# A change to a kernel

A Trainium2 kernel in raw Bass. Each change is traced through the code before it is run; then its result is given, and at the end why.

## The inputs

From the reference program:

~~~python
kernel_name = 'mk_gnn_resnorm_d2_gnn_r8_a1c2d4'
~~~

The reference program's inputs, by name, type and shape:

~~~text
x: float32 [6250, 128]
src: int32 [106250]
dst: int32 [106250]
edge_attr_128: float32 [106250, 128]
L0_gnn_W: float32 [256, 384]
L0_gnn_b: float32 [256]
L0_gnn_gamma: float32 [256]
L0_gnn_beta: float32 [256]
L1_gnn_W1: float32 [128, 64]
L1_gnn_b1: float32 [64]
L1_gnn_W2: float32 [64, 128]
L1_gnn_b2: float32 [128]
L1_gnn_gamma: float32 [128]
L1_gnn_beta: float32 [128]
~~~

## The kernel

This version passes the check below. Parts that the changes do not touch are left out, as marked.

~~~python
from contextlib import ExitStack
import concourse.bass as bass
from concourse import mybir
ALU = mybir.AluOpType
ACT = mybir.ActivationFunctionType
AX_X = mybir.AxisListType.X
F32 = mybir.dt.float32
BF16 = mybir.dt.bfloat16
I32 = mybir.dt.int32
I16 = mybir.dt.int16
F16 = mybir.dt.float16
PE_ENGINE = mybir.EngineType.PE
DVE_ENGINE = mybir.EngineType.DVE
P = 128
N_NODES, N_EDGES, H = 6250, 106250, 128
Z = 2 * H
BLOCKS = -(-N_NODES // P)
ROWS = BLOCKS * P
LAST = N_NODES - (BLOCKS - 1) * P
T_IN = N_EDGES // P
TAIL = N_EDGES - P * T_IN
T_ALL = T_IN + 1
G_IN = 10
N_GROUPS_IN = T_IN // G_IN
G = 8
# ... lines 26 to 31 stand in the diff
ALPHA = 0.2
INVALID = 127 * P
def wait(eng, semaphore, value):
    if not isinstance(value, int) or value > 0:
        eng.wait_ge(semaphore, value)
def settle(eng, turns):
    eng.sem_inc(turns, 1)
def groups(eng, front, back, n, slots, lag=1):
    def turn(g, s, use):
        if not isinstance(g, int) or g < n:
            front(g, s, use)
        if back is not None and not (isinstance(g, int) and g < lag):
            back(g - lag, (s - lag) % slots, use if s >= lag else use - 1)
    for g in range(2 * slots):
        turn(g, g % slots, g // slots + 1)
    with eng.Fori(2, n // slots) as it:
        for s in range(slots):
            turn(slots * it + s, s, it + 1)
    if back is not None:
        for g in range(n, n + lag):
            turn(g, g % slots, g // slots + 1)
def build(nc, x, src, dst, edge, W, bias, gamma0, beta0, W1, b1, W2, b2, gamma1, beta1, out):
    ctx = ExitStack()
    with ctx:
        def sb(name, shape, dt):
# ... lines 57 to 68 stand in the diff
        ones = sb("ones", [P, P], F32)
        tri = sb("tri", [P, P], F32)
        iota1 = sb("iota1", [P, P], F32)
        iota1b = sb("iota1b", [P, P], BF16)
        iota1h = sb("iota1h", [P, P], F16)
        iota_t = sb("iota_t", [P, SLOTS], F16)
        row0 = sb("row0", [P, P], F32)
        blk_row = sb("blk_row", [1, 2, P * 7], I32)
        srcloc = sb("srcloc", [P, SLOTS], F32)
        l1_loc = sb("l1_loc", [P, SLOTS], F32)
        l1_idx = sb("l1_idx", [P, SLOTS], I32)
        weT = sb("weT", [P, Z], F32)
        stat = sb("stat", [P, 16], F32)
        bn_s = stat[:, 0:2]
        bn_t = stat[:, 2:4]
        ARENA = 39000
        arena = sb("arena", [P, ARENA], F32)
        cursor = [0]
        def fresh(at=0):
            cursor[0] = at
        def tmp(shape, dt):
            n = 1
            for s in shape:
                n *= s
            words = n if dt in (F32, I32) else -(-n // 2)
            v = arena[:, cursor[0]:cursor[0] + words]
            cursor[0] += words
            assert cursor[0] <= ARENA, cursor[0]
            if dt != F32:
                v = v.bitcast(dt)
                if dt in (BF16, I16, F16):
                    v = v[:, 0:n]
            if len(shape) == 2:
                v = v.rearrange("p (a b) -> p a b", a=shape[0])
            elif len(shape) == 3:
                v = v.rearrange("p (a b c) -> p a b c", a=shape[0], b=shape[1])
            return v
        psum = ctx.enter_context(nc.psum_tensor("psum", [P, 8, 512], F32))
        def bank(i):
            return psum[:, i, :]
        src_i = tmp([T_ALL], I32)
        dst_i = tmp([T_ALL], I32)
        loc1 = tmp([T_ALL], F32)
        row_i = tmp([T_ALL], I32)
        lane_f = tmp([T_ALL], F32)
        tile_f = tmp([T_ALL], F32)
        v_a = tmp([T_ALL], F32)
        v_b = tmp([T_ALL], F32)
# ... lines 117 to 123 stand in the diff
                work[n] for n in ("tiles", "tend", "tstart", "tcmp", "blkf", "blki", "tnum"))
            def vector(dve):
                def after(ins):
                    after.n += 1
                    ins.then_inc(s["chain"], 1)
                    dve.wait_ge(s["chain"], after.n)
                after.n = 0
                for b in range(BLOCKS):
                    if b >= 4:
                        dve.wait_ge(s["counted"], b - 3)
                    if scalar_counts:
                        nc.vector.tensor_scalar(h_ring[:, b % 4, :], hi, float(b), None, ALU.is_equal).then_inc(s["hot"], 1)
                    else:
                        nc.vector.tensor_scalar(h_ring[:, b % 4, :], hi, float(b), None, ALU.is_equal, ALU.add,
                                                accum_out=cnt[:, b:b + 1]).then_inc(s["counted"], 1)
                dve.wait_ge(s["tot"], 1)
                total, before = bank(7)[:, 0:BLOCKS], bank(7)[:, 64:64 + BLOCKS]
                after(nc.vector.tensor_scalar(tnum, total, 127.0, None, ALU.add))
                after(nc.vector.tensor_scalar(tnum, tnum, 7, None, ALU.logical_shift_right))
                after(nc.vector.tensor_copy(tiles, tnum))
                after(nc.vector.tensor_tensor_scan(tend, tiles, tiles, 0.0, ALU.add, ALU.bypass))
# ... lines 145 to 150 stand in the diff
                dve.wait_ge(s["chain"], after.n)
                after(nc.vector.tensor_reduce(blkf, tcmp, op=ALU.add, axis=AX_X))
                after(nc.vector.tensor_scalar(blkf, blkf, float(BLOCKS - 1), None, ALU.min))
                nc.vector.tensor_copy(blki, blkf).then_inc(s["blk"], 1)
                nc.vector.memset(pos, 0.0).then_inc(s["pick"], 1)
                for b in range(BLOCKS):
                    if b >= 4:
                        dve.wait_ge(s["pick"], b - 2)
                    nc.vector.tensor_scalar(h_ring[:, b % 4, :], hi, float(b), None, ALU.is_equal).then_inc(s["hot2"], 1)
                    scan = psum[:, 2 * (b % 2):2 * (b % 2) + 2, :].rearrange("p a b -> p (a b)")[:, 0:T_ALL]
                    dve.wait_ge(s["hot2"], b + 1)
                    if b >= 2:
                        dve.wait_ge(s["pick"], b)
                    nc.vector.tensor_tensor_scan(scan, h_ring[:, b % 4, :], h_ring[:, b % 4, :], offs[:, b:b + 1],
                                                 ALU.add, ALU.bypass).then_inc(s["scan"], 1)
                    dve.wait_ge(s["scan"], b + 1)
                    dve.wait_ge(s["pick"], b + 1)
                    nc.vector.copy_predicated(pos, h_ring[:, b % 4, :].bitcast(I16), scan).then_inc(s["pick"], 1)
                dve.wait_ge(s["pick"], BLOCKS + 1)
            def scalar(act):
                for b in range(BLOCKS):
# ... lines 172 to 174 left out
                    nc.scalar.activation(work["junk"][:, b % 2, :], h_ring[:, b % 4, :], ACT.Copy,
                                         accum_out=cnt[:, b:b + 1]).then_inc(s["counted"], 1)
            def tensor(pe):
                pe.wait_ge(s["counted"], BLOCKS)
                nc.tensor.matmul(bank(7)[:, 0:BLOCKS], ones[:], cnt, start=True, stop=True)
                nc.tensor.matmul(bank(7)[:, 64:64 + BLOCKS], tri[:], cnt, start=True, stop=True).then_inc(s["tot"], 1)
# ... lines 181 to 187 left out
        def place_work(junk):
            w = dict(tiles=tmp([BLOCKS], F32), tend=tmp([BLOCKS], F32), tstart=tmp([BLOCKS], F32),
                     tcmp=tmp([7, BLOCKS], F32), blkf=tmp([7], F32), blki=tmp([7], I32), tnum=tmp([BLOCKS], I32),
                     tile_id=tmp([7], F32))
            if junk:
                w["junk"] = tmp([2, T_ALL], BF16)
            return w
        fresh(EARLY)
        w_sb = tmp([2, 3 * H], F32)
        wabT = tmp([2 * Z], F32)
        bias_bc = tmp([Z], F32)
        xT = tmp([2, P], F32)
        a_f = tmp([4, Z], F32)
        b_f = tmp([4, Z], F32)
        hi = tmp([T_ALL], F32)
        hi_i = tmp([T_ALL], I32)
        pos = tmp([T_ALL], F32)
        pos_i = tmp([T_ALL], I32)
        h_ring = tmp([4, T_ALL + 1], BF16)[:, :, 0:T_ALL]
# ... lines 207 to 225 stand in the diff
                sp.wait_ge(s_ci, 3)
                for ids, col in ((src, src_i), (dst, dst_i)):
                    sp.dma_start(col[:, 0:T_IN], ids[0:P * T_IN].rearrange("(p t) -> p t", p=P)).then_inc(s_load, 16)
                    sp.dma_start(col[0:TAIL, T_IN:T_ALL], ids[P * T_IN:N_EDGES].rearrange("(p t) -> p t", t=1)).then_inc(s_load, 16)
                sp.dma_start(w_sb, W.rearrange("(h p) k -> p h k", p=P)).then_inc(s_w, 16)
# ... lines 231 to 242 stand in the diff
                nc.gpsimd.memset(dst_i[:, T_IN:T_ALL], INVALID).then_inc(s_ci, 1)
                nc.gpsimd.memset(x_sb[:, BLOCKS - 1, :], 0.0).then_inc(s_ci, 1)
                nc.gpsimd.memset(zeros, 0.0).then_inc(s_zero, 1)
# ... lines 246 to 266 stand in the diff
                        nc.gpsimd.tensor_tensor(a, a, aparts[:, b, 0, :], ALU.subtract).then_inc(s_r1, 1)
                    if b >= 1:
# ... lines 269 to 274 stand in the diff
                act.wait_ge(s_wt, 1)
                nc.scalar.activation(wabT, bank(4), ACT.Copy).then_inc(s_we, 1)
                nc.scalar.activation(weT[:], bank(5)[:, 0:Z], ACT.Copy).then_inc(s_we, 1)
                def xt(b):
                    act.wait_ge(s_xt, b + 1)
                    if b >= 2:
                        act.wait_ge(s_ab, b - 1)
                    nc.scalar.activation(xT[:, b % 2, :], bank(6)[:, 0:P], ACT.Copy).then_inc(s_xe, 1)
                xt(0)
                for b in range(BLOCKS + 1):
                    if b + 1 < BLOCKS:
                        xt(b + 1)
                    if b < BLOCKS:
                        act.wait_ge(s_ab, b + 1)
                        nc.scalar.activation(aparts[:, b, 0, :], bank(4 + b % 2)[:, 0:Z], ACT.Copy).then_inc(s_ac, 1)
                        if b >= 4:
                            act.wait_ge(s_sp, b - 3)
                            act.wait_ge(s_bst[b % 4], 16 * (b // 4))
# ... lines 293 to 302 left out
            def _(dve):
                n = [0]
                def after(ins):
                    n[0] += 1
                    ins.then_inc(s_kc, 1)
                    dve.wait_ge(s_kc, n[0])
                dve.wait_ge(s_load, 64)
                after(nc.vector.tensor_scalar(hi_i, src_i, 7, None, ALU.logical_shift_right))
                after(nc.vector.tensor_copy(hi, hi_i))
                after(nc.vector.tensor_scalar(pos_i, src_i, P - 1, None, ALU.bitwise_and))
                dve.wait_ge(s_const, N_CONST)
                pv(dve)
                after(nc.vector.tensor_scalar(loc1, pos_i, 1.0, None, ALU.add))
                after(nc.vector.tensor_copy(pos_i, pos))
                after(nc.vector.tensor_scalar(hi_i, pos_i, P - 1, None, ALU.bitwise_and))
                after(nc.vector.tensor_scalar(pos_i, pos_i, 7, None, ALU.logical_shift_right))
                after(nc.vector.tensor_copy(hi, pos_i))
                after(nc.vector.scalar_tensor_tensor(pos, hi_i, float(SLOTS), hi, ALU.mult, ALU.add))
                after(nc.vector.tensor_copy(row_i, pos))
            @block.tensor
            def _(pe):
                pe.wait_ge(s_w, 32)
                pe.wait_ge(s_const, N_CONST)
# ... lines 326 to 329 left out
                last.then_inc(s_wt, 1)
                pt(pe)
                pe.wait_ge(s_x, 32)
                pe.wait_ge(s_we, 2)
                def transpose(b):
                    if b >= 1:
                        pe.wait_ge(s_xe, b)
                    nc.tensor.transpose(bank(6)[:, 0:P], x_sb[:, b, :], ident[:]).then_inc(s_xt, 1)
                transpose(0)
                for b in range(BLOCKS):
                    if b + 1 < BLOCKS:
                        transpose(b + 1)
                    pe.wait_ge(s_xe, b + 1)
                    if b >= 2:
                        pe.wait_ge(s_bc, b - 1)
                    nc.tensor.matmul(bank(4 + b % 2), xT[:, b % 2, :], wabT, start=True, stop=False)
                    nc.tensor.matmul(bank(4 + b % 2)[:, 0:Z], row0[:], bias_bc, start=False, stop=True).then_inc(s_ab, 1)
        fresh(EARLY)
# ... lines 348 to 360 stand in the diff
        l_a = tmp([SLOTS], F32)
        l_b = tmp([SLOTS], I32)
        l_c = tmp([SLOTS], I32)
        assert cursor[0] <= APARTS_AT, (cursor[0], APARTS_AT)
        s_kc2, s_const2 = sem("key_chain2"), sem("const2")
        pv2, _, pt2, ps2 = place_steps("bydst", hi2, pos2, cnt2, offs2, h_ring2, pwork2, False)
        s_el = [sem(f"edges_loaded{i}") for i in range(2)]
        s_er = [sem(f"rows_ready{i}") for i in range(2)]
        s_es = [sem(f"rows_scattered{i}") for i in range(2)]
        s_tl, s_tr, s_ts = sem("tail_loaded"), sem("tail_ready"), sem("tail_scattered")
# ... lines 371 to 377 stand in the diff
                sp.dma_start(t_buf[0:TAIL, 0:H], edge[P * T_IN:N_EDGES, :]).then_inc(s_tl, 16)
                def load(g, s):
                    sp.dma_start(e_buf[:, s, :, 0:H], edge_in[:, bass.ds(g * G_IN, G_IN), :]).then_inc(s_el[s], 16)
                load(0, 0)
                load(1, 1)
                with sp.Fori(1, N_GROUPS_IN // 2) as it:
                    for s in range(2):
                        sp.wait_ge(s_es[s], it * (16 * G_IN))
                        settle(sp, s_sp_turn)
                        load(2 * it + s, s)
                sp.wait_ge(s_es[0], (N_GROUPS_IN // 2) * 16 * G_IN)
                load(N_GROUPS_IN - 1, 0)
                ps2(sp, 1)
            @block.scalar
            def _(act):
                def fill(g, s):
                    cols = bass.ds(g * G_IN, G_IN)
                    nc.scalar.activation(e_buf[:, s, :, H:H + 1].bitcast(I32).rearrange("p g a -> p (g a)"), dst_i[:, cols], ACT.Copy).then_inc(s_er[s], 1)
                    nc.scalar.activation(e_buf[:, s, :, H + 1:H + 2].rearrange("p g a -> p (g a)"), loc1[:, cols], ACT.Copy).then_inc(s_er[s], 1)
                    nc.scalar.activation(e_idx[:, s, :], row_i[:, cols], ACT.Copy).then_inc(s_er[s], 1)
                nc.scalar.activation(t_buf[:, H:H + 1].bitcast(I32), dst_i[:, T_IN:T_ALL], ACT.Copy).then_inc(s_tr, 1)
                nc.scalar.activation(t_buf[:, H + 1:H + 2], loc1[:, T_IN:T_ALL], ACT.Copy).then_inc(s_tr, 1)
                fill(0, 0)
                fill(1, 1)
                with act.Fori(1, N_GROUPS_IN // 2) as it:
                    for s in range(2):
                        act.wait_ge(s_es[s], it * (16 * G_IN))
                        fill(2 * it + s, s)
# ... lines 406 to 408 left out
            def _(pool):
                nc.gpsimd.iota(pwork2["tile_id"], [[1, 7]], base=0, channel_multiplier=7, allow_small_or_imprecise_dtypes=True).then_inc(s_const2, 1)
                def scatter(it1, s):
# ... lines 412 to 414 left out
                    for k in range(G_IN):
                        nc.gpsimd.indirect_dma_start(rec_rows, bass.IndirectOffsetOnAxis(e_idx[:, s, k:k + 1], 0),
# ... lines 417 to 419 left out
                nc.gpsimd.indirect_dma_start(rec_rows, bass.IndirectOffsetOnAxis(row_i[0:TAIL, T_IN:T_ALL], 0),
                                             t_buf[0:TAIL, :], None).then_inc(s_ts, 16)
                with pool.Fori(0, N_GROUPS_IN // 2) as it:
                    for s in range(2):
                        scatter(it + 1, s)
# ... lines 425 to 429 left out
            def _(dve):
                n = [0]
                def after(ins):
                    n[0] += 1
                    ins.then_inc(s_kc2, 1)
                    dve.wait_ge(s_kc2, n[0])
# ... lines 436 to 440 left out
                after(nc.vector.tensor_scalar(pos_j2, pos_i2, P - 1, None, ALU.bitwise_and))
                after(nc.vector.tensor_scalar(lane_f, pos_j2, 1.0, None, ALU.add))
                after(nc.vector.tensor_scalar(pos_i2, pos_i2, 7, None, ALU.logical_shift_right))
                after(nc.vector.tensor_copy(tile_f, pos_i2))
                after(nc.vector.tensor_scalar(hi2[:, T_IN:T_ALL], hi2[:, T_IN:T_ALL], 64.0, 4096.0, ALU.is_ge, ALU.mult))
                after(nc.vector.tensor_tensor(tile_f[:, T_IN:T_ALL], tile_f[:, T_IN:T_ALL], hi2[:, T_IN:T_ALL], ALU.add))
                after(nc.vector.tensor_scalar(pos_i2, src_i, 2, None, ALU.logical_shift_right))
                after(nc.vector.tensor_copy(v_a, pos_i2))
                after(nc.vector.tensor_scalar(pos_i2, src_i, 3, None, ALU.bitwise_and))
                after(nc.vector.tensor_scalar(pos_j2, dst_i, P - 1, None, ALU.bitwise_and))
                after(nc.vector.tensor_scalar(pos2, pos_i2, 256.0, 1.0, ALU.mult, ALU.add))
                after(nc.vector.tensor_tensor(v_b, pos2, pos_j2, ALU.add))
                def hots(t, s, used):
                    if used is not None:
                        dve.wait_ge(s_list, used)
                    col = bass.ds(t, 1)
                    nc.vector.tensor_scalar(hot_tile[:, s, :], iota_t[:], tile_f[:, col], None, ALU.is_equal)
                    for k, v in enumerate((v_a, v_b)):
# ... lines 459 to 469 stand in the diff
                after(nc.vector.tensor_copy(l_b.rearrange("p (a n) -> p a n", a=2), both[:, 2:4, :]))
                after(nc.vector.tensor_scalar(l_c, l_b, 255, None, ALU.bitwise_and))
                after(nc.vector.tensor_copy(l1_loc[:], l_c))
                after(nc.vector.tensor_scalar(l_c, l_b, 8, None, ALU.logical_shift_right))
                after(nc.vector.scalar_tensor_tensor(l1_idx[:], l_a, 4.0, l_c, ALU.mult, ALU.add))
            @block.tensor
            def _(pe):
                pt2(pe)
                def product(t1, s, start, stop):
                    pe.wait_ge(s_hot, t1)
                    for k in range(2):
                        for h in range(2):
                            last = nc.tensor.matmul(bank(4 + 2 * k + h)[:, 0:HALF], hot_lane[:, s, k, :],
# ... lines 483 to 493 stand in the diff
        rec = tmp([YS, YG, REC], F32)
        bg = tmp([YS, YG, Z], F32)
        zb = tmp([YS, YG, Z], F32)
        hot = tmp([YS, YG, P], BF16)
        hotT = tmp([YS, YG, P], BF16)
        eT = tmp([YS, YG, P], F32)
        acc = tmp([2, 2 * Z], F32)
        assert cursor[0] <= APARTS_AT, (cursor[0], APARTS_AT)
        s_rl = [sem(f"rec_loaded{i}") for i in range(YS)]
        s_bg = [sem(f"b_gathered{i}") for i in range(YS)]
        s_zs = [sem(f"z_stored{i}") for i in range(YS)]
        s_oh, s_oht, s_ohe, s_et, s_ee = sem("hot"), sem("hot_transposed"), sem("hotT_copied"), sem("e_transposed"), sem("eT_copied")
        s_zp, s_za, s_sq, s_acc, s_accz, s_sl = sem("z_product"), sem("z_added"), sem("z_squared"), sem("squares_added"), sem("z_accumulated"), sem("srcloc_copied")
        s_fin, s_fc, s_gb = sem("sums_done"), sem("stat_chain"), sem("gamma_loaded")
        acc_z = bank(7)
        sums = bank(0)
        with nc.Block() as block:
            @block.sync
            def _(sp):
# ... lines 513 to 515 left out
                def load(g, s, use):
# ... lines 517 to 521 left out
                    sp.dma_start(rec[:, s, :, :], rec_d[:, bass.ds(g * YG, YG), :]).then_inc(s_rl[s], 16)
                groups(sp, load, None, Y_GROUPS, YS)
            @block.gpsimd
            def _(pool):
                def gather(g, s, use):
# ... lines 527 to 529 left out
                    for k in range(YG):
                        nc.gpsimd.indirect_dma_start(bg[:, s, k, :], None, b_tab,
                                                     bass.IndirectOffsetOnAxis(rec[:, s, k, H:H + 1].bitcast(I32), 0)).then_inc(s_bg[s], 16)
# ... lines 533 to 536 left out
            def _(dve):
                def hots(g, s, use):
                    wait(dve, s_rl[s], use * 16)
                    wait(dve, s_oht, g - 3)
                    for k in range(YG):
                        last = nc.vector.tensor_scalar(hot[:, s, k, :], iota1b[:], rec[:, s, k, H + 1:H + 2], None, ALU.is_equal)
                    last.then_inc(s_oh, 1)
                def add(g, s, use):
                    wait(dve, s_bg[s], use * (16 * YG))
                    wait(dve, s_zs[s], (use - 1) * 16)
                    for q in range(2):
                        wait(dve, s_zp, 2 * g + (q + 1))
                        nc.vector.tensor_tensor(zb[:, s, 2 * q:2 * q + 2, :].rearrange("p a z -> p (a z)"), bank(3 + q % 2),
                                                bg[:, s, 2 * q:2 * q + 2, :].rearrange("p a z -> p (a z)"), ALU.add).then_inc(s_za, 1)
# ... lines 551 to 554 left out
                        nc.vector.tensor_tensor(acc_z, zb[:, s, 2 * q:2 * q + 2, :].rearrange("p a z -> p (a z)"), acc_z, ALU.add).then_inc(s_accz, 1)
                def accumulate(n, b):
                    wait(dve, s_sq, n + 1)
                    wait(dve, s_acc, n + 1)
                    nc.vector.tensor_tensor(acc[:, 0, :], bank(5 + b), acc[:, 0, :], ALU.add).then_inc(s_acc, 1)
                nc.vector.memset(acc[:, 0, :], 0.0).then_inc(s_acc, 1)
                nc.vector.memset(acc_z, 0.0).then_inc(s_accz, 1)
                groups(dve, hots, add, Y_GROUPS, YS, lag=2)
# ... lines 563 to 566 left out
                def after(ins):
                    n[0] += 1
                    ins.then_inc(s_fc, 1)
                    dve.wait_ge(s_fc, n[0])
# ... lines 571 to 573 left out
                after(nc.vector.tensor_scalar(mean, sums[:, 0:2], 1.0 / N_EDGES, None, ALU.mult))
                after(nc.vector.tensor_scalar(ex2, sums[:, 2:4], 1.0 / N_EDGES, None, ALU.mult))
                after(nc.vector.tensor_tensor(var, mean, mean, ALU.mult))
                after(nc.vector.tensor_tensor(var, ex2, var, ALU.subtract))
                after(nc.vector.tensor_scalar(var, var, 0.0, BN_EPS, ALU.max, ALU.add))
                dve.wait_ge(s_fin, 2)
                after(nc.vector.reciprocal(ex2, var))
                after(nc.vector.tensor_tensor(bn_s, ex2, stat[:, 4:6], ALU.mult))
                after(nc.vector.tensor_tensor(mean, mean, bn_s, ALU.mult))
                after(nc.vector.tensor_tensor(bn_t, stat[:, 6:8], mean, ALU.subtract))
                after(nc.vector.tensor_scalar(stat[:, 4:5], bn_s[:, 0:1], -1.0, None, ALU.mult))
                after(nc.vector.tensor_scalar(stat[:, 5:6], bn_t[:, 0:1], -1.0, None, ALU.mult))
            @block.scalar
            def _(act):
                def copies(g, s, use):
                    wait(act, s_rl[s], use * 16)
                    nc.scalar.activation(srcloc[:, bass.ds(g * YG, YG)], rec[:, s, :, H + 1:H + 2].rearrange("p g a -> p (g a)"), ACT.Copy).then_inc(s_sl, 1)
# ... lines 591 to 595 left out
                def square(g, s, use):
# ... lines 597 to 600 left out
                    act.dma_start(z_d[:, bass.ds(g * YG, YG), :], zb[:, s, :, :]).then_inc(s_zs[s], 16)
# ... lines 602 to 607 left out
            def _(pe):
# ... lines 609 to 619 left out
                def product(g, s, use):
                    _, blocks = nc.values_load_multi_w_load_instructions(
                        blk_row[0:1, 0, bass.ds(g * YG, YG)], engines=[PE_ENGINE], min_val=0, max_val=BLOCKS - 1,
                        skip_runtime_bounds_check_because="the ids are clamped when made")
                    wait(pe, s_ohe, g + 1)
                    wait(pe, s_ee, g + 1)
                    for q in range(2):
                        wait(pe, s_za, 2 * g + (q - 1))
                        for a in range(2):
                            k = 2 * q + a
                            zp = bank(3 + q % 2)[:, a * Z:(a + 1) * Z]
                            nc.tensor.matmul(zp, eT[:, s, k, :], weT[:], start=True, stop=False)
                            for part in range(3):
                                rhs = aparts[:, bass.ds(blocks[k], 1), part, :].rearrange("p a z -> p (a z)")
                                last = nc.tensor.matmul(zp, hotT[:, s, k, :], rhs, start=False, stop=(part == 2))
                        last.then_inc(s_zp, 1)
                groups(pe, transposes, product, Y_GROUPS, YS)
# ... lines 637 to 639 left out
                for h in range(2):
                    for col, which in ((h, 1), (2 + h, 0)):
                        for a in range(2):
                            last = nc.tensor.matmul(sums[:, col:col + 1], acc[:, which, a * Z + h * H:a * Z + (h + 1) * H], ones[:, 0:1],
# ... lines 644 to 646 left out
        fresh()
# ... lines 648 to 656 left out
        s_zl = [sem(f"z_loaded{i}") for i in range(2)]
        (s_hf, s_zt, s_ex, s_va, s_cl, s_lg, s_sig, s_spl, s_msgT, s_mt, s_mc, s_sc, s_fl) = (
            sem(n) for n in ("hot32", "z_transposed", "exps", "v_scaled", "exps_held", "logs", "sigmoid",
                             "softplus", "messageT", "message_transposed", "message_copied", "segment_product", "segment_added"))
        def halves(eng, step, lag):
            for m in range(12):
                step(m, m % 4, m // 4)
            with eng.Fori(3, N_HALVES // 4) as it:
                for j in range(4):
                    step(4 * it + j, j, it)
            for m in range(N_HALVES, N_HALVES + lag):
                step(m, m % 4, m // 4)
        def there(n):
            return not isinstance(n, int) or 0 <= n < N_HALVES
        with nc.Block() as block:
            @block.sync
            def _(sp):
                def load(g, s, use):
                    wait(sp, s_zt, 2 * g - 2)
                    settle(sp, s_sp_turn)
                    sp.dma_start(zl[:, s, :, :], z_d[:, bass.ds(g * G, G), :]).then_inc(s_zl[s], 16)
                groups(sp, load, None, N_GROUPS, 2)
            @block.tensor
            def _(pe):
                def step(m, j, it):
                    if there(m):
                        h, s = j % 2, j // 2
                        wait(pe, s_zl[s], it * 16 + 16)
# ... lines 685 to 707 left out
                halves(pe, step, AT_SUM)
            @block.scalar
            def _(act):
                def step(m, j, it):
# ... lines 712 to 729 left out
                halves(act, step, AT_LOG)
            @block.gpsimd
            def _(pool):
                def step(m, j, it):
                    n, h, r = m - AT_MULT, (j - AT_MULT) % 2, (j - AT_MULT) % 4
                    if there(n):
# ... lines 736 to 738 left out
                        nc.gpsimd.tensor_tensor(mT[:, h, :], spl[:, h, :], sig[:, r, :], ALU.mult).then_inc(s_msgT, 1)
                halves(pool, step, AT_MULT)
            @block.vector
            def _(dve):
                def step(m, j, it):
# ... lines 744 to 755 left out
                    if there(n):
                        _, blocks = nc.values_load_multi_w_load_instructions(
                            blk_row[0:1, 0, bass.ds(n * 4, 4)], engines=[DVE_ENGINE], min_val=0, max_val=BLOCKS - 1,
                            skip_runtime_bounds_check_because="the ids are clamped when made")
                        wait(dve, s_sc, n + 1)
                        for k in range(4):
                            wait(dve, s_fl, 4 * n + (k - 1) + 2)
                            dest = agg[:, k % 2, bass.ds(blocks[k], 1), :].rearrange("p a f -> p (a f)")
                            nc.vector.tensor_tensor(dest, bank(SUMS)[:, k * P:(k + 1) * P], dest, ALU.add).then_inc(s_fl, 1)
# ... lines 765 to 769 left out
                    if there(n):
                        wait(dve, s_sc, n - 3)
                        for k in range(4):
                            col = srcloc[:, n * 4 + k:n * 4 + k + 1] if isinstance(n, int) else srcloc[:, bass.ds(n * 4 + k, 1)]
                            last = nc.vector.tensor_scalar(hotf[:, r, k, :], iota1[:], col, None, ALU.is_equal)
# ... lines 775 to 777 left out
                halves(dve, step, AT_ADD)
# ... lines 779 to 781 left out
        s_n, s_nq, s_xs = sem("norm0_chain"), sem("norm0_root"), sem("x1_stored")
        def bc(v):
            return v.unsqueeze(2).broadcast_to([P, BLOCKS, H])
        def layernorm(after, root, y, scr, eps):
            mean, var, rs = red[:, 0, :], red[:, 1, :], red[:, 2, :]
            after(nc.vector.tensor_reduce(mean, y, op=ALU.add, axis=AX_X))
            after(nc.vector.tensor_scalar(mean, mean, 1.0 / H, None, ALU.mult))
            after(nc.vector.tensor_tensor(y, y, bc(mean), ALU.subtract))
            after(nc.vector.tensor_tensor(scr, y, y, ALU.mult))
            after(nc.vector.tensor_reduce(var, scr, op=ALU.add, axis=AX_X))
            after(nc.vector.tensor_scalar(var, var, 1.0 / H, eps, ALU.mult, ALU.add))
            root()
            after(nc.vector.reciprocal(rs, var))
            after(nc.vector.tensor_tensor(y, y, bc(rs), ALU.mult))
        with nc.Block() as block:
            @block.vector
            def _(dve):
                n = [0]
                def after(ins):
                    n[0] += 1
                    ins.then_inc(s_n, 1)
                    dve.wait_ge(s_n, n[0])
# ... lines 804 to 807 left out
                after(nc.vector.tensor_tensor(y, y, agg[:, 1, :, :], ALU.add))
                after(nc.vector.scalar_tensor_tensor(fl(y), fl(x_sb[:]), 2.0, fl(y), ALU.mult, ALU.add))
# ... lines 810 to 822 left out
        x1_at = cursor[0] - 8 * BLOCKS - BLOCKS * (H + 1)
        fresh()
        xg = tmp([2, G, H + 1], F32)
        hotg = tmp([2, G, P], F32)
        gi = tmp([2, G], I32)
        gl = tmp([2, G], F32)
        agg1 = tmp([2, BLOCKS, H + 1], F32)
        assert cursor[0] <= x1_at, (cursor[0], x1_at)
        s_xg = [sem(f"x1_gathered{i}") for i in range(2)]
        s_gi, s_hg, s_sg, s_fg = sem("list_columns"), sem("hot_by_dst"), sem("average_product"), sem("average_added")
        with nc.Block() as block:
            @block.scalar
            def _(act):
                def columns(g, s, use):
                    wait(act, s_xg[s], (use - 1) * (16 * G))
                    wait(act, s_hg, g - 1)
                    nc.scalar.activation(gi[:, s, :], l1_idx[:, bass.ds(g * G, G)], ACT.Copy).then_inc(s_gi, 1)
                    nc.scalar.activation(gl[:, s, :], l1_loc[:, bass.ds(g * G, G)], ACT.Copy).then_inc(s_gi, 1)
                groups(act, columns, None, N_GROUPS, 2)
            @block.gpsimd
            def _(pool):
                def gather(g, s, use):
# ... lines 845 to 847 left out
                    for k in range(G):
                        nc.gpsimd.indirect_dma_start(xg[:, s, k, :], None, x1_tab, bass.IndirectOffsetOnAxis(gi[:, s, k:k + 1], 0)).then_inc(s_xg[s], 16)
                groups(pool, gather, None, N_GROUPS, 2)
            @block.tensor
            def _(pe):
                def product(g, s, use):
                    wait(pe, s_hg, g + 1)
                    wait(pe, s_xg[s], use * (16 * G))
                    for q in range(4):
                        wait(pe, s_fg, 8 * g - 16 + 2 * q + 4)
                        for a in range(2):
                            last = nc.tensor.matmul(bank(4 * s + q)[:, a * 256:a * 256 + H + 1], hotg[:, s, 2 * q + a, :], xg[:, s, 2 * q + a, :],
                                                    start=True, stop=True)
                        last.then_inc(s_sg, 1)
                groups(pe, product, None, N_GROUPS, 2)
            @block.vector
            def _(dve):
                def hots(g, s, use):
                    wait(dve, s_gi, 2 * g + 2)
                    wait(dve, s_sg, 4 * g - 4)
                    for k in range(G):
                        last = nc.vector.tensor_scalar(hotg[:, s, k, :], iota1[:], gl[:, s, k:k + 1], None, ALU.is_equal)
                    last.then_inc(s_hg, 1)
                def add(g, s, use):
                    _, blocks = nc.values_load_multi_w_load_instructions(
                        blk_row[0:1, 1, bass.ds(g * G, G)], engines=[DVE_ENGINE], min_val=0, max_val=BLOCKS - 1,
                        skip_runtime_bounds_check_because="the ids are clamped when made")
                    for q in range(4):
                        wait(dve, s_sg, 4 * g + (q + 1))
                        for a in range(2):
                            k = 2 * q + a
                            wait(dve, s_fg, 8 * g + (k + 1))
                            dest = agg1[:, a, bass.ds(blocks[k], 1), :].rearrange("p a f -> p (a f)")
                            nc.vector.tensor_tensor(dest, bank(4 * s + q)[:, a * 256:a * 256 + H + 1], dest, ALU.add).then_inc(s_fg, 1)
                nc.vector.memset(agg1[:, 0, :, :], 0.0).then_inc(s_fg, 1)
                nc.vector.memset(agg1[:, 1, :, :], 0.0).then_inc(s_fg, 1)
                groups(dve, hots, add, N_GROUPS, 2)
# ... lines 885 to 891 left out
        assert cursor[0] <= x1_at
        s_wl, s_t1, s_t1c, s_m1, s_m1c, s_m2, s_m2c = (sem(n) for n in (
            "w12_loaded", "x1_transposed", "x1T_copied", "mlp1", "mlp1_relu", "mlp2", "mlp2_copied"))
        s_f, s_fq, s_fc2, s_out = sem("finish_chain"), sem("finish_asked"), sem("finish_root"), sem("out_stored")
        CH = [(b, min(4, BLOCKS - b)) for b in range(0, BLOCKS, 4)]
        with nc.Block() as block:
            @block.sync
            def _(sp):
# ... lines 900 to 903 left out
                for i, v in enumerate((b2, gamma1, beta1)):
                    sp.dma_start(bc3[:, i, :], v.rearrange("(a n) -> a n", a=1).broadcast_to([P, H])).then_inc(s_wl, 16)
                sp.wait_ge(s_fq, 5)
                sp.dma_start(out[0:(BLOCKS - 1) * P, :].rearrange("(b p) f -> p b f", p=P), enh[:, 0:BLOCKS - 1, :]).then_inc(s_out, 16)
                sp.dma_start(out[(BLOCKS - 1) * P:N_NODES, :], enh[0:LAST, BLOCKS - 1, :]).then_inc(s_out, 16)
# ... lines 909 to 954 left out
            def _(dve):
                n = [0]
                def after(ins):
                    n[0] += 1
                    ins.then_inc(s_f, 1)
                    dve.wait_ge(s_f, n[0])
# ... lines 961 to 967 left out
                after(nc.vector.tensor_tensor(sm, sm, sc, ALU.add))
                after(nc.vector.tensor_scalar(cntv, sm[:, :, H:H + 1].rearrange("p b a -> p (b a)"), 1.0, None, ALU.max))
                after(nc.vector.reciprocal(cntv, cntv))
                after(nc.vector.tensor_tensor(sm[:, :, 0:H], sm[:, :, 0:H], bc(cntv), ALU.mult))
                after(nc.vector.tensor_tensor(sm[:, :, 0:H], x1[:, :, 0:H], sm[:, :, 0:H], ALU.subtract))
                after(nc.vector.tensor_tensor(sm[:, :, 0:H], sm[:, :, 0:H], sm[:, :, 0:H], ALU.mult))
                after(nc.vector.tensor_reduce(red[:, 3, :], sm[:, :, 0:H], op=ALU.add, axis=AX_X))
                dve.sem_inc(s_fq, 1)
                bcv = lambda i: bc3[:, i, :].unsqueeze(1).broadcast_to([P, BLOCKS, H])
                dve.wait_ge(s_m2c, len(CH))
                after(nc.vector.tensor_tensor(enh, enh, bcv(0), ALU.add))
                dve.wait_ge(s_fq, 2)
                after(nc.vector.tensor_scalar(red[:, 3, :], red[:, 3, :], ALPHA, None, ALU.mult))
                after(nc.vector.tensor_tensor(enh, enh, bc(red[:, 3, :]), ALU.mult))
                after(nc.vector.tensor_tensor(enh, enh, x1[:, :, 0:H], ALU.add))
                layernorm(after, root, enh, x_sb[:], LN_EPS)
                after(nc.vector.tensor_tensor(enh, enh, bcv(1), ALU.mult))
                after(nc.vector.tensor_tensor(enh, enh, bcv(2), ALU.add))
                after(nc.vector.tensor_tensor(enh, enh, x1[:, :, 0:H], ALU.add))
# ... lines 987 to 990 left out
def kernel(**inputs):
# ... lines 992 to 997 left out
    for name in _INS:
        a = _np.ascontiguousarray(inputs[name])
        arrays[f"in_{name}"] = a
        args.append(nc.dram_tensor(f"in_{name}", a.shape, _mybir.dt.from_np(a.dtype), kind="ExternalInput").ap())
    args.append(nc.dram_tensor("out_0", (N_NODES, H), _mybir.dt.float32, kind="ExternalOutput").ap())
# ... lines 1003 to 1005 left out
~~~

## The check

Each version is built for the chip and then run in the instruction-level simulator with its race detector on. The run must end, and the outputs must be finite and agree with the reference within bounds. A version can fail by a data race, a semaphore race, a deadlock, NaN or inf, wrong values, a read of memory that it has not written, or a refusal by the build. The simulator fills memory that was never written with NaN and refuses most reads of bytes that still belong to an earlier tile.

## Change 1, to the kernel above

~~~diff
--- before.py
+++ after.py
@@ -26,6 +26,7 @@
 SLOTS = -(-((N_EDGES + BLOCKS * (P - 1)) // P) // (2 * G)) * (2 * G)
 N_GROUPS = SLOTS // G
 HALF = SLOTS // 2
+PAD_COLS = BLOCKS + (SLOTS - T_ALL)
 REC = H + 2
 BN_EPS = 1e-5
 LN_EPS = 1e-5
@@ -57,12 +58,12 @@
             return ctx.enter_context(nc.sbuf_tensor(name, shape, dt))
         def sem(name):
             return ctx.enter_context(nc.semaphore(name))
-        rec_d = nc.dram_tensor("rec_d", (P, SLOTS, REC), F32).ap()
+        rec_rows = nc.dram_tensor("rec_d", ((SLOTS + PAD_COLS) * P, REC), F32).ap()
+        rec_d = rec_rows[0:SLOTS * P].rearrange("(p t) r -> p t r", p=P)
         b_tab = nc.dram_tensor("b_tab", (ROWS, Z), F32).ap()
         z_d = nc.dram_tensor("z_d", (P, SLOTS, Z), F32).ap()
         x1_tab = nc.dram_tensor("x1_tab", (ROWS, H + 1), F32).ap()
         blk_d = nc.dram_tensor("blk_d", (2, P, 7), I32).ap()
-        rec_rows = rec_d.rearrange("p t r -> (p t) r")
         x_sb = sb("x_sb", [P, BLOCKS, H], F32)
         ident = sb("ident", [P, P], F32)
         identb = sb("identb", [P, P], BF16)
@@ -117,7 +118,7 @@
         EARLY = cursor[0]
         APARTS_AT = ARENA - BLOCKS * 3 * Z // 2
         aparts = arena[:, APARTS_AT:ARENA].bitcast(BF16).rearrange("p (b k z) -> p b k z", b=BLOCKS, k=3)
-        def place_steps(tag, hi, pos, cnt, offs, h_ring, work, scalar_counts):
+        def place_steps(tag, hi, pos, cnt, offs, h_ring, work, scalar_counts, pads=None):
             s = {n: sem(f"{tag}_{n}") for n in
                  ("hot", "counted", "tot", "hot2", "scan", "pick", "chain", "blk", "blkd", "blkr")}
             tiles, tend, tstart, tcmp, blkf, blki, tnum = (
@@ -145,6 +146,8 @@
                 after(nc.vector.tensor_tensor(tstart, tend, tiles, ALU.subtract))
                 after(nc.vector.tensor_scalar(tstart, tstart, 128.0, -1.0, ALU.mult, ALU.add))
                 after(nc.vector.tensor_tensor(offs, before, tstart, ALU.add))
+                if pads is not None:
+                    pads(after, total, tiles, tend)
                 for c in range(7):
                     nc.vector.tensor_scalar(tcmp[:, c, :], tend, work["tile_id"][:, c:c + 1], None, ALU.is_le).then_inc(s["chain"], 1)
                 after.n += 7
@@ -207,19 +210,32 @@
         cnt = tmp([BLOCKS], F32)
         offs = tmp([BLOCKS], F32)
         pwork = place_work(True)
-        Z_RUN, Z_REP = 4, 20
-        ZERO_TILES = Z_RUN * Z_REP
-        zeros = tmp([Z_RUN * REC], F32)
+        zeros = tmp([REC], F32)
+        pad_row = tmp([PAD_COLS], F32)
+        pad_is = tmp([PAD_COLS], F32)
+        pad_i = tmp([PAD_COLS], I32)
+        lane = tmp([1], F32)
+        no_row, first_row = tmp([PAD_COLS], F32), tmp([PAD_COLS], F32)
         assert cursor[0] <= APARTS_AT, (cursor[0], APARTS_AT)
         s_const, s_ci, s_load, s_x, s_w = sem("const"), sem("const_int"), sem("ids_loaded"), sem("x_loaded"), sem("w_loaded")
         s_turn, s_sp_turn = sem("pool_turns"), sem("sync_turns")
-        s_zero, s_zeroed, s_kc = sem("zeros_ready"), sem("rec_zeroed"), sem("key_chain")
+        s_zero, s_pad, s_padded, s_kc = sem("zeros_ready"), sem("pads_found"), sem("pads_written"), sem("key_chain")
         s_wt, s_we, s_xt, s_xe = sem("w_transposed"), sem("w_copied"), sem("x_transposed"), sem("x_copied")
         s_ab, s_ac, s_bc, s_am = sem("ab_product"), sem("a_copied"), sem("b_copied"), sem("a_middle")
         s_r1, s_sp = sem("a_rest"), sem("a_split")
         s_bst = [sem(f"b_stored{i}") for i in range(4)]
-        pv, pa, pt, ps_ = place_steps("bysrc", hi, pos, cnt, offs, h_ring, pwork, True)
-        N_CONST = 11
+        N_CONST = 14
+        def find_pads(after, total, tiles, tend):
+            at_end, behind = slice(0, BLOCKS), slice(BLOCKS, PAD_COLS)
+            after(nc.vector.scalar_tensor_tensor(pad_is[:, at_end], tiles, float(P), total, ALU.mult, ALU.subtract))
+            after(nc.vector.tensor_scalar(pad_is[:, at_end], pad_is[:, at_end], lane, float(P), ALU.add, ALU.is_ge))
+            after(nc.vector.tensor_scalar(pad_row[:, behind], iota1[:, 0:SLOTS - T_ALL], tend[:, BLOCKS - 1:BLOCKS], None, ALU.add))
+            after(nc.vector.tensor_copy(pad_row[:, at_end], tend))
+            after(nc.vector.tensor_scalar(pad_is[:, behind], pad_row[:, behind], float(SLOTS), None, ALU.is_le))
+            after(nc.vector.tensor_tensor(pad_row, pad_row, first_row, ALU.add))
+            after(nc.vector.tensor_tensor(pad_row, pad_row, pad_is, ALU.mult))
+            nc.vector.tensor_tensor(pad_i, pad_row, no_row, ALU.add).then_inc(s_pad, 1)
+        pv, pa, pt, ps_ = place_steps("bysrc", hi, pos, cnt, offs, h_ring, pwork, True, find_pads)
         with nc.Block() as block:
             @block.sync
             def _(sp):
@@ -231,12 +247,7 @@
                 sp.dma_start(bias_bc, bias.rearrange("(a n) -> a n", a=1).broadcast_to([P, Z])).then_inc(s_w, 16)
                 sp.dma_start(x_sb[:, 0:BLOCKS - 1, :], x[0:(BLOCKS - 1) * P, :].rearrange("(b p) f -> p b f", p=P)).then_inc(s_x, 16)
                 sp.dma_start(x_sb[0:LAST, BLOCKS - 1, :], x[(BLOCKS - 1) * P:N_NODES, :]).then_inc(s_x, 16)
-                sp.wait_ge(s_zero, 2)
-                for c in range(SLOTS // ZERO_TILES):
-                    sp.dma_start(rec_d[:, c * ZERO_TILES:(c + 1) * ZERO_TILES, :].rearrange("p (a t) r -> p a (t r)", a=Z_REP),
-                                 zeros.unsqueeze(1).broadcast_to([P, Z_REP, Z_RUN * REC])).then_inc(s_zeroed, 16)
                 ps_(sp, 0)
-                sp.wait_ge(s_zeroed, 16 * (SLOTS // ZERO_TILES))
             @block.gpsimd
             def _(pool):
                 nc.gpsimd.memset(src_i[:, T_IN:T_ALL], INVALID).then_inc(s_ci, 1)
@@ -246,21 +257,27 @@
                 nc.gpsimd.memset(ident[:], 0.0).then_inc(s_const, 1)
                 nc.gpsimd.memset(ones[:], 1.0).then_inc(s_const, 1)
                 pool.wait_ge(s_zero, 1)
-                nc.gpsimd.memset(zeros.bitcast(I32).rearrange("p (t r) -> p t r", r=REC)[:, :, H:H + 1], N_NODES).then_inc(s_zero, 1)
+                nc.gpsimd.memset(zeros.bitcast(I32)[:, H:H + 1], N_NODES).then_inc(s_zero, 1)
                 for ramp, first in ((iota1[:], 1), (iota1b[:], 1), (iota1h[:], 1), (iota_t[:], 0)):
                     nc.gpsimd.iota(ramp, [[1, ramp.shape[1]]], base=first, channel_multiplier=0,
                                    allow_small_or_imprecise_dtypes=True).then_inc(s_const, 1)
                 nc.gpsimd.iota(pwork["tile_id"], [[1, 7]], base=0, channel_multiplier=7, allow_small_or_imprecise_dtypes=True).then_inc(s_const, 1)
-                pool.wait_ge(s_const, 7)
+                for col, first, per_col, step in ((lane, 0, 1, 1), (no_row, P * SLOTS, P, 1), (first_row, -1 - P * SLOTS, -P, SLOTS - 1)):
+                    nc.gpsimd.iota(col, [[per_col, col.shape[1]]], base=first, channel_multiplier=step, allow_small_or_imprecise_dtypes=True).then_inc(s_const, 1)
+                pool.wait_ge(s_const, 10)
                 nc.gpsimd.affine_select(out=ident[:], in_=ident[:], compare_op=ALU.not_equal, fill=1.0, base=0,
                                         pattern=[[-1, P]], channel_multiplier=1).then_inc(s_const, 1)
                 nc.gpsimd.affine_select(out=tri[:], in_=ones[:], compare_op=ALU.is_gt, fill=0.0, base=0,
                                         pattern=[[1, P]], channel_multiplier=-1).then_inc(s_const, 1)
                 nc.gpsimd.affine_select(out=row0[:], in_=ones[:], compare_op=ALU.is_equal, fill=0.0, base=0,
                                         pattern=[[0, P]], channel_multiplier=1).then_inc(s_const, 1)
-                pool.wait_ge(s_const, 10)
+                pool.wait_ge(s_const, 13)
                 nc.gpsimd.tensor_copy(identb[:], ident[:]).then_inc(s_const, 1)
+                pool.wait_ge(s_zero, 2)
+                pool.wait_ge(s_pad, 1)
                 for b in range(BLOCKS + 1):
+                    for c in range(2 * b, min(2 * b + 2, PAD_COLS)):
+                        nc.gpsimd.indirect_dma_start(rec_rows, bass.IndirectOffsetOnAxis(pad_i[:, c:c + 1], 0), zeros, None).then_inc(s_padded, 16)
                     if b < BLOCKS:
                         a = a_f[:, b % 4, :]
                         pool.wait_ge(s_ac, 2 * b + 2)
@@ -269,6 +286,7 @@
                         pool.wait_ge(s_am, b)
                         nc.gpsimd.tensor_tensor(aparts[:, b - 1, 2, :], a_f[:, (b - 1) % 4, :], aparts[:, b - 1, 1, :],
                                                 ALU.subtract).then_inc(s_sp, 1)
+                pool.wait_ge(s_padded, 16 * PAD_COLS)
             @block.scalar
             def _(act):
                 pa(act)
@@ -348,13 +366,19 @@
         e_buf = tmp([2, G_IN, REC], F32)
         e_idx = tmp([2, G_IN], I32)
         t_buf = tmp([REC], F32)
-        hot_tile = tmp([2, SLOTS], F16)
-        hot_lane = tmp([2, 2, P], F16)
+        HOTS = 5
+        hot_tile = tmp([HOTS, SLOTS], F16)
         hi2 = tmp([T_ALL], F32)
         pos2 = tmp([T_ALL], F32)
         pos_i2 = tmp([T_ALL], I32)
         pos_j2 = tmp([T_ALL], I32)
+        ring_at = cursor[0]
         h_ring2 = tmp([4, T_ALL + 1], BF16)[:, :, 0:T_ALL]
+        ring_end = cursor[0]
+        fresh(ring_at)
+        hot_lane = tmp([HOTS, 2, P], F16)
+        assert cursor[0] <= ring_end
+        fresh(ring_end)
         cnt2 = tmp([BLOCKS], F32)
         offs2 = tmp([BLOCKS], F32)
         pwork2 = place_work(False)
@@ -371,7 +395,7 @@
         s_hot, s_list = sem("one_hots"), sem("list_product")
         edge_in = edge[0:P * T_IN, :].rearrange("(p t) f -> p t f", p=P)
         UL = 10
-        assert T_IN % UL == 0 and N_NODES < ROWS
+        assert T_IN % UL == 0 and UL % HOTS == 0 and N_NODES < ROWS
         with nc.Block() as block:
             @block.sync
             def _(sp):
@@ -459,11 +483,11 @@
                         last = nc.vector.tensor_scalar(hot_lane[:, s, k, :], iota1h[:], lane_f[:, col], v[:, col], ALU.is_equal, ALU.mult)
                     last.then_inc(s_hot, 1)
                 for t in range(UL):
-                    hots(t, t % 2, t - 1 if t >= 2 else None)
+                    hots(t, t % HOTS, t + 1 - HOTS if t >= HOTS else None)
                 with dve.Fori(1, T_IN // UL) as it:
                     for k in range(UL):
-                        hots(it * UL + k, k % 2, it * UL + (k - 1))
-                hots(T_IN, T_IN % 2, T_IN - 1)
+                        hots(it * UL + k, k % HOTS, it * UL + (k + 1 - HOTS))
+                hots(T_IN, T_IN % HOTS, T_ALL - HOTS)
                 dve.wait_ge(s_list, T_ALL)
                 both = psum[:, 4:8, 0:HALF]
                 after(nc.vector.tensor_copy(l_a.rearrange("p (a n) -> p a n", a=2), both[:, 0:2, :]))
@@ -483,11 +507,11 @@
                                                     hot_tile[:, s, h * HALF:(h + 1) * HALF], start=start, stop=stop)
                     last.then_inc(s_list, 1)
                 for t in range(UL):
-                    product(t + 1, t % 2, t == 0, False)
+                    product(t + 1, t % HOTS, t == 0, False)
                 with pe.Fori(1, T_IN // UL) as it:
                     for k in range(UL):
-                        product(it * UL + (k + 1), k % 2, False, False)
-                product(T_ALL, T_IN % 2, False, True)
+                        product(it * UL + (k + 1), k % HOTS, False, False)
+                product(T_ALL, T_IN % HOTS, False, True)
         fresh()
         YG, YS = 4, 4
         Y_GROUPS = SLOTS // YG
~~~

### Trace

1. The hunks in order:
   - `PAD_COLS` is added.
   - `rec_d` becomes a view of a larger `rec_rows` in DRAM.
   - `place_steps` takes `pads` and calls it after `offs`.
   - In the first arena phase `zeros` shrinks. `pad_row`, `pad_is`, `pad_i`, `lane`, `no_row`, `first_row`, semaphores `s_pad` and `s_padded`, and `find_pads` are new. `N_CONST` goes from 11 to 14.
   - The sync queue loses its zero fill and the `s_zeroed` wait.
   - Pool gains three iotas, shifted `s_const` waits, 98 indirect scatters and an `s_padded` wait.
   - In the second phase there are five `hot_tile` slots, and five `hot_lane` slots laid over `h_ring2`. The DVE and PE loops index modulo `HOTS`.

2. Constants: `BLOCKS` = 49, `T_IN` = 830, `TAIL` = 10, `T_ALL` = 831. `SLOTS` = ceil(878/16)*16 = 880, and `PAD_COLS` = 49 + 49 = 98. `rec_rows` has (880+98)*128 = 125184 rows. The first 112640 form `rec_d` as row = p*880 + t, the layout that `scalar_tensor_tensor(pos, hi_i, float(SLOTS), hi, ...)` assumes.

3. Do the pads at block ends come out right? Ranks in a block run from 0 to total-1 starting at 128*tstart. `pad_is = tiles*128 - total`, then `(pad_is + lane) >= 128`. With total 130 and tiles 2 this is 126 + lane >= 128, so lanes 2 to 127, which are the unused lanes of the second tile. With total 256 it is 0 + lane, so none. With total 0 there are none either. The tile is `tend`-1 through the -1 in `first_row`. Correct.

4. Do the tiles behind the last block come out right? `iota1` starts at 1, so column j holds tend_last + 1 + j, and minus 1 that is tile tend_last + j. The smallest tend_last is ceil(106250/128) = 831, so 49 columns reach tile 879. `is_le` 880 masks anything past the end. Real records and pads together cover all 112640 rows, so the later read of `rec_d` meets no unwritten DRAM.

5. Row arithmetic: `first_row` = -1 - 112640 - 128j + 879p, and `no_row` = 112640 + 128j + p. With mask 1 the sum is tend - 1 + 880p. With mask 0 it is 112640 + 128j + p, at most 125183, which is in bounds. All magnitudes are below 2^24, exact in the fp32 ALU. The last op writes int32 `pad_i`.

6. Could one scatter, or two in flight, name a row twice? Within a column the rows differ by 880p or by p. The Trainium skill's DMA page requires unique indices within one DMA, and that holds for a mixed column too, because the dump rows lie above 112639. Across columns, two blocks share `tend` only if the later one has zero tiles, which masks it; dump rows are separated by 128j. No overlap.

7. Operands of `find_pads`: `total` in bank 7 is the only PSUM input of its instruction, beside `tiles` in SBUF. `lane` and `tend[:, 48:49]` are [P,1] scalars. Every dependent op goes through `after`, which counts `s["chain"]`. The final op increments `s_pad` instead; it writes only `pad_i`, which no later DVE op touches. The following `tcmp` ops only read `tend`. Closed. The extra bank 7 read precedes any reuse, since the printed PE work of this block afterwards uses banks 4 to 6.

8. `s_const` count: ident and ones 2, four iotas 6, `tile_id` 7, three new ones 10, three selects 13, the copy 14. The waits at 10 and 13 and `N_CONST` = 14 match. DVE waits `N_CONST` before `pv`, so `lane`, `no_row`, `first_row` and `iota1` are complete. All the increments come from Pool.

9. `zeros`: the first memset raises `s_zero` to 1, Pool waits 1, the column memset raises it to 2, and Pool waits 2 before the scatters. The record still holds 6250 at H, an existing `b_tab` row, and 0 at H+1. The scatter has the same form as the `t_buf` one, with a [P, 130] source.

10. Can Pool's `wait_ge(s_pad, 1)` close a cycle? `s_pad` needs DVE counting, which needs ACT's `pa(act)` and PE's `pt`. ACT runs `pa(act)` before any wait on `s_sp`. PE reaches `pt` after `s_w` and `s_const`. DVE needs `s_load` and `s_const`. None needs the Pool loop. The sync queue's ids wait only on the `s_ci` memsets, which come before. No cycle.

11. Scatter loop: b = 0 issues c = 0, 1; b = 24 issues 48, 49; b = 48 issues 96, 97; b = 49 issues none. The total is 98, so `s_padded` reaches 1568, the value awaited. The removed `s_zeroed` wait ordered the zero fill before the edge scatters. The new wait sits at the end of the same Block and does that job for the pads. It also covers reuse of `zeros` and `pad_i` by the next phase.

12. Space in phase one: EARLY = 8*831 = 6648. Weights, bias, xT, a_f and b_f take 3840; four id arrays 3324; ring 1664; cnt and offs 98; work 560 + 831; new group 130 + 5*98 + 1 = 621. The end is 17586 words against `APARTS_AT` = 39000 - 18816 = 20184.

13. Space in phase two: 6648 + 2600 + 20 + 130 + 2200 + 3324 + 1664 + 98 + 560 + 2640 = 19884 words, or 79536 bytes against 80736. The assertion holds by 300 words. `hot_lane` takes 5*2*128/2 = 640 words inside the 1664-word ring.

14. Is `h_ring2` still in use when `hot_lane` is written? With `scalar_counts` False only DVE uses the ring. `pv` ends with `wait_ge(s["pick"], BLOCKS + 1)`, after the last `copy_predicated`, and each scan is awaited. The `hots` helper is first called after the list-key chain that follows. Closed, given that lines 436 to 440 hold the `pv2` call.

15. Slot reuse: t = 5 waits `s_list` >= 1, product 0 done, slot 0. At it = 1, k = 0, t = 10 waits 6, product 5 done. A middle trip t = 407 waits 403, product 402 done, slot 2. The last, t = 830, waits 826, product 825 done, slot 0. PE's product(t+1, t % 5) waits `s_hot` >= t+1. UL = 10 is divisible by 5, so the trip index k % 5 equals t % 5. DVE runs at most five ahead, with no cycle. PE completes matmuls in order per the Trainium skill's TensorE page, so the increment on the last matmul covers both operands' slots.

16. Weighing: no fault was met. The riskiest new access is the set of unordered pad scatters into `rec_rows` followed by the edge scatters. It is closed by the disjoint `no_row` rows and `pool.wait_ge(s_padded, 16 * PAD_COLS)`. The forecast is a pass. The remaining doubt lies in how the builder takes the large iota bases.

Verdict before the run: it passes the check (chance of passing: 88 in 100).

### Result

The version passed the check.

## Why change 1 passed

A near version failed with a data race:

~~~text
RaceCondition: Single-core race (core 0)
WRITE(rec_d) without proper synchronization with prior op WRITE(rec_d) that updates pads_written to 16, but this WRITE only waited on pads_written >= 0. Both are SDMA packets (numbered per (queue, engine) ring, over the whole run, in the order their producers registered them): prior is packet #0 on SWDGE queue 0 (qPoolDynamic) engine 0; current is packet #1 on SWDGE queue 0 (qPoolDynamic) engine 0: same ring (engine 0), but no packet from #0 up to (not including) #1 carries DMB or WB, and a bit on the later packet itself orders nothing before it. Remedy: DMB or WB on the earlier packet (or one [cut]
[cut]
~~~

From that version to this one:

~~~diff
--- before.py
+++ after.py
@@ -27,4 +27,5 @@
 N_GROUPS = SLOTS // G
 HALF = SLOTS // 2
+PAD_COLS = BLOCKS + (SLOTS - T_ALL)
 REC = H + 2
 BN_EPS = 1e-5
@@ -58,5 +59,5 @@
         def sem(name):
             return ctx.enter_context(nc.semaphore(name))
-        rec_rows = nc.dram_tensor("rec_d", ((SLOTS + 1) * P, REC), F32).ap()
+        rec_rows = nc.dram_tensor("rec_d", ((SLOTS + PAD_COLS) * P, REC), F32).ap()
         rec_d = rec_rows[0:SLOTS * P].rearrange("(p t) r -> p t r", p=P)
         b_tab = nc.dram_tensor("b_tab", (ROWS, Z), F32).ap()
@@ -211,9 +212,9 @@
         pwork = place_work(True)
         zeros = tmp([REC], F32)
-        PAD_COLS = BLOCKS + (SLOTS - T_ALL)
         pad_row = tmp([PAD_COLS], F32)
         pad_is = tmp([PAD_COLS], F32)
         pad_i = tmp([PAD_COLS], I32)
-        lane, no_row, first_row = tmp([1], F32), tmp([1], F32), tmp([1], F32)
+        lane = tmp([1], F32)
+        no_row, first_row = tmp([PAD_COLS], F32), tmp([PAD_COLS], F32)
         assert cursor[0] <= APARTS_AT, (cursor[0], APARTS_AT)
         s_const, s_ci, s_load, s_x, s_w = sem("const"), sem("const_int"), sem("ids_loaded"), sem("x_loaded"), sem("w_loaded")
@@ -232,7 +233,7 @@
             after(nc.vector.tensor_copy(pad_row[:, at_end], tend))
             after(nc.vector.tensor_scalar(pad_is[:, behind], pad_row[:, behind], float(SLOTS), None, ALU.is_le))
-            after(nc.vector.tensor_scalar(pad_row, pad_row, first_row, None, ALU.add))
+            after(nc.vector.tensor_tensor(pad_row, pad_row, first_row, ALU.add))
             after(nc.vector.tensor_tensor(pad_row, pad_row, pad_is, ALU.mult))
-            nc.vector.tensor_scalar(pad_i, pad_row, no_row, None, ALU.add).then_inc(s_pad, 1)
+            nc.vector.tensor_tensor(pad_i, pad_row, no_row, ALU.add).then_inc(s_pad, 1)
         pv, pa, pt, ps_ = place_steps("bysrc", hi, pos, cnt, offs, h_ring, pwork, True, find_pads)
         with nc.Block() as block:
@@ -262,6 +263,6 @@
                                    allow_small_or_imprecise_dtypes=True).then_inc(s_const, 1)
                 nc.gpsimd.iota(pwork["tile_id"], [[1, 7]], base=0, channel_multiplier=7, allow_small_or_imprecise_dtypes=True).then_inc(s_const, 1)
-                for col, first, step in ((lane, 0, 1), (no_row, P * SLOTS, 1), (first_row, -1 - P * SLOTS, SLOTS - 1)):
-                    nc.gpsimd.iota(col, [[1, 1]], base=first, channel_multiplier=step, allow_small_or_imprecise_dtypes=True).then_inc(s_const, 1)
+                for col, first, per_col, step in ((lane, 0, 1, 1), (no_row, P * SLOTS, P, 1), (first_row, -1 - P * SLOTS, -P, SLOTS - 1)):
+                    nc.gpsimd.iota(col, [[per_col, col.shape[1]]], base=first, channel_multiplier=step, allow_small_or_imprecise_dtypes=True).then_inc(s_const, 1)
                 pool.wait_ge(s_const, 10)
                 nc.gpsimd.affine_select(out=ident[:], in_=ident[:], compare_op=ALU.not_equal, fill=1.0, base=0,
~~~

The easiest place to break is between the 98 pad scatters, since Pool issues them with no wait on `s_padded` until `pool.wait_ge(s_padded, 16 * PAD_COLS)`. They must therefore write disjoint rows. Real pad rows are disjoint by tile. Masked lanes need their own dump rows: `(no_row, P * SLOTS, P, 1)` gives 112640 + 128j + p for column j, at most 125183, inside the (880 + 98) * 128 = 125184 rows of `rec_rows`. `first_row` carries -128j, so an unmasked lane still lands on tend - 1 + 880p.

In the near version `no_row` was one column, `tmp([1], F32)`, with rows 112640 + p for every column, and `rec_rows` had only `(SLOTS + 1) * P` rows. Two scatters with the same lane masked then wrote one row. The message reports WRITE(rec_d) against WRITE(rec_d), where the later one waited only on `pads_written >= 0` and both are on one ring with no barrier. The prior op raises `pads_written` to 16, so it is the first pad scatter; the later one is likely the column 1 scatter, though the message does not name the pair. The skill's DMA page states the deciding rule: two DMAs on one engine or queue are not ordered, and only the completion semaphore orders them.

On a chip. No chip run of this version is shown, and a pass in the simulator leaves that open.

The trace in hindsight. The forecast was right. Step 6 decided it, with step 5: dump rows "separated by 128j", hence no overlap between scatters in flight, which is what the near version lacked. Recounting bears out 880 slots, 98 columns, a highest row of 125183, `s_const` at 14, `s_padded` at 1568, 17586 and 19884 words against 20184, and the slot waits 1, 6, 403 and 826. Step 14 rested on left-out lines for the `pv2` call. The pass settles, for the build and simulator, step 16's doubt over the large iota bases.

To carry over. When several indirect scatters are in flight without waits and masked lanes go to a dump area, check that the dump rows differ between scatters as well as between lanes, and that the DRAM tensor has rows for all of them.
